# Array packing for the attention and low-rank feed-forward matmuls, with a new PSUM and SBUF layout for the second phase

A Trainium2 kernel in Tile, reviewed for correctness before it was run.

## The reference

~~~python
import numpy as np
import jax
import jax.numpy as jnp
def _softmax(x, axis=-1):
    return jax.nn.softmax(x, axis=axis)
def _gelu(x):
    return jax.nn.gelu(x, approximate=True)
def _silu(x):
    return jax.nn.silu(x)
def _sigmoid(x):
    return jax.nn.sigmoid(x)
def _layernorm(x, axis=-1, eps=1e-5):
    m = jnp.mean(x, axis=axis, keepdims=True)
    v = jnp.var(x, axis=axis, keepdims=True)
    return (x - m) / jnp.sqrt(v + eps)
def _scatter_add(tgt, idx, src, axis=0):
    return tgt.at[idx].add(src)
def _segment_sum(src, seg, n):
    return jax.ops.segment_sum(src, seg, n)
kernel_name = 'mk_conv_attn_hybrid_d2_conv_nchw384_bd3b13'
def setup_inputs(seed: int = 0):
    np.random.seed(seed)
    _w = jnp.asarray
    def _rec_inputs():
        import jax
        import jax.numpy as jnp
        _gk = jax.random.key(seed)
        x = -0.0005963 + 1.001 * jax.random.normal(jax.random.fold_in(_gk, 1), (8, 384, 32, 32), jnp.float32)
        return x
    x = _rec_inputs()
    def _L0_conv_setup():
        import jax, jax.numpy as jnp
        import numpy as np
        D_STATE = 16
        D_CONV = 4
        def rmsnorm(x, w, eps=1e-06):
            return x * jax.lax.rsqrt(jnp.mean(x * x, axis=-1, keepdims=True) + eps) * w
        def silu(x):
            return x * jax.nn.sigmoid(x)
        def mamba(x, in_proj_w, conv1d_w, conv1d_b, x_proj_w, dt_proj_w, dt_proj_b, A_log, D_param, out_proj_w):
            B, L, C = x.shape
            dt_rank = dt_proj_w.shape[1]
            xz = jnp.einsum('blc,ec->ble', x, in_proj_w)
            u, z = jnp.split(xz, 2, axis=-1)
            uc = jax.lax.conv_general_dilated(u.transpose(0, 2, 1), conv1d_w[:, None, :], (1,), [(D_CONV - 1, 0)], dimension_numbers=('NCH', 'OIH', 'NCH'), feature_group_count=C)
            u = silu((uc + conv1d_b[None, :, None]).transpose(0, 2, 1))
            x_dbl = jnp.einsum('blc,ec->ble', u, x_proj_w)
            dt, Bm, Cm = jnp.split(x_dbl, [dt_rank, dt_rank + D_STATE], axis=-1)
            delta = jax.nn.softplus(jnp.einsum('blr,dr->bld', dt, dt_proj_w) + dt_proj_b)
            A = -jnp.exp(A_log)
            deltaA = jnp.exp(delta[..., None] * A)
            deltaBu = (delta * u)[..., None] * Bm[:, :, None, :]
            def step(h, inp):
                dA, dBu, c = inp
                h = dA * h + dBu
                return (h, jnp.einsum('bdn,bn->bd', h, c))
            h0 = jnp.zeros((B, C, D_STATE), x.dtype)
            _, ys = jax.lax.scan(step, h0, (deltaA.transpose(1, 0, 2, 3), deltaBu.transpose(1, 0, 2, 3), Cm.transpose(1, 0, 2)))
            y = ys.transpose(1, 0, 2) + u * D_param
            y = y * silu(z)
            return jnp.einsum('bld,od->blo', y, out_proj_w)
        key = jax.random.key(seed)
        ks = jax.random.split(key, 10)
        B, C, H, W = (8, 384, 32, 32)
        dt_rank = 24
        s = 0.02
        f32 = jnp.float32
        return {'x': jax.random.normal(ks[0], (B, C, H, W), f32), 'norm_w': jnp.ones((C,), f32), 'in_proj_w': jax.random.normal(ks[1], (2 * C, C), f32) * s, 'conv1d_w': jax.random.normal(ks[2], (C, D_CONV), f32) * 0.2, 'conv1d_b': jnp.zeros((C,), f32), 'x_proj_w': jax.random.normal(ks[3], (dt_rank + 2 * D_STATE, C), f32) * s, 'dt_proj_w': jax.random.normal(ks[4], (C, dt_rank), f32) * 0.1, 'dt_proj_b': jax.random.uniform(ks[5], (C,), f32, -4.0, -2.0), 'A_log': jnp.log(jnp.tile(jnp.arange(1, D_STATE + 1, dtype=f32), (C, 1))), 'D_param': jnp.ones((C,), f32), 'out_proj_w': jax.random.normal(ks[6], (C, C), f32) * s, 'scale_mod': jnp.full((1,), 0.25, f32), 'dw_w': jax.random.normal(ks[7], (C, 3, 3), f32) * 0.1, 'dw_b': jnp.zeros((C,), f32), 'res_scale': jnp.full((1,), 0.5, f32)}
    _L0_conv_all = _L0_conv_setup()
    _L0_conv_in = {k: v for k, v in _L0_conv_all.items() if k in ('norm_w', 'in_proj_w', 'conv1d_w', 'conv1d_b', 'x_proj_w', 'dt_proj_w', 'dt_proj_b', 'A_log', 'D_param', 'out_proj_w', 'scale_mod', 'dw_w', 'dw_b', 'res_scale', )}
    del _L0_conv_all
    def _L1_attn_setup():
        import jax, jax.numpy as jnp
        import numpy as np
        B, T, C = (4, 2048, 384)
        NUM_HEADS, HEAD_SIZE = (6, 64)
        key = jax.random.key(seed)
        ks = jax.random.split(key, 6)
        s = 1.0 / np.sqrt(C)
        return {'x': jax.random.normal(ks[0], (B, T, C), dtype=jnp.float32), 'Wq': jax.random.normal(ks[1], (C, NUM_HEADS * HEAD_SIZE), dtype=jnp.float32) * s, 'bq': jnp.zeros((NUM_HEADS * HEAD_SIZE,), dtype=jnp.float32), 'Wk': jax.random.normal(ks[2], (C, NUM_HEADS * HEAD_SIZE), dtype=jnp.float32) * s, 'bk': jnp.zeros((NUM_HEADS * HEAD_SIZE,), dtype=jnp.float32), 'Wv': jax.random.normal(ks[3], (C, NUM_HEADS * HEAD_SIZE), dtype=jnp.float32) * s, 'bv': jnp.zeros((NUM_HEADS * HEAD_SIZE,), dtype=jnp.float32), 'Wo': jax.random.normal(ks[4], (NUM_HEADS * HEAD_SIZE, C), dtype=jnp.float32) * s, 'bo': jnp.zeros((C,), dtype=jnp.float32)}
    _L1_attn_all = _L1_attn_setup()
    _L1_attn_in = {k: v for k, v in _L1_attn_all.items() if k in ('Wq', 'bq', 'Wk', 'bk', 'Wv', 'bv', 'Wo', 'bo', )}
    del _L1_attn_all
    def _L1_ffn_setup():
        import jax, jax.numpy as jnp
        import numpy as np
        D_MODEL = 384
        D_FF = 1536
        key = jax.random.key(seed)
        k_x, k1, k2, k3, k4 = jax.random.split(key, 5)
        std = 0.02
        return {'x': jax.random.normal(k_x, (16, 2048, D_MODEL), dtype=jnp.float32), 'c_fc_1': std * jax.random.normal(k1, (1536, 32), dtype=jnp.float32), 'c_fc_2': std * jax.random.normal(k2, (1, 12), dtype=jnp.float32), 'c_proj_1': std * jax.random.normal(k3, (32, 1536), dtype=jnp.float32), 'c_proj_2': std * jax.random.normal(k4, (12, 1), dtype=jnp.float32)}
    _L1_ffn_all = _L1_ffn_setup()
    _L1_ffn_in = {k: v for k, v in _L1_ffn_all.items() if k in ('c_fc_1', 'c_fc_2', 'c_proj_1', 'c_proj_2', )}
    del _L1_ffn_all
    return {
        "x": x,
        "L0_conv_norm_w": _L0_conv_in["norm_w"],
        "L0_conv_in_proj_w": _L0_conv_in["in_proj_w"],
        "L0_conv_conv1d_w": _L0_conv_in["conv1d_w"],
        "L0_conv_conv1d_b": _L0_conv_in["conv1d_b"],
        "L0_conv_x_proj_w": _L0_conv_in["x_proj_w"],
        "L0_conv_dt_proj_w": _L0_conv_in["dt_proj_w"],
        "L0_conv_dt_proj_b": _L0_conv_in["dt_proj_b"],
        "L0_conv_A_log": _L0_conv_in["A_log"],
        "L0_conv_D_param": _L0_conv_in["D_param"],
        "L0_conv_out_proj_w": _L0_conv_in["out_proj_w"],
        "L0_conv_scale_mod": _L0_conv_in["scale_mod"],
        "L0_conv_dw_w": _L0_conv_in["dw_w"],
        "L0_conv_dw_b": _L0_conv_in["dw_b"],
        "L0_conv_res_scale": _L0_conv_in["res_scale"],
        "L1_attn_Wq": _L1_attn_in["Wq"],
        "L1_attn_bq": _L1_attn_in["bq"],
        "L1_attn_Wk": _L1_attn_in["Wk"],
        "L1_attn_bk": _L1_attn_in["bk"],
        "L1_attn_Wv": _L1_attn_in["Wv"],
        "L1_attn_bv": _L1_attn_in["bv"],
        "L1_attn_Wo": _L1_attn_in["Wo"],
        "L1_attn_bo": _L1_attn_in["bo"],
        "L1_ffn_c_fc_1": _L1_ffn_in["c_fc_1"],
        "L1_ffn_c_fc_2": _L1_ffn_in["c_fc_2"],
        "L1_ffn_c_proj_1": _L1_ffn_in["c_proj_1"],
        "L1_ffn_c_proj_2": _L1_ffn_in["c_proj_2"],
    }
def reference(x, L0_conv_norm_w, L0_conv_in_proj_w, L0_conv_conv1d_w, L0_conv_conv1d_b, L0_conv_x_proj_w, L0_conv_dt_proj_w, L0_conv_dt_proj_b, L0_conv_A_log, L0_conv_D_param, L0_conv_out_proj_w, L0_conv_scale_mod, L0_conv_dw_w, L0_conv_dw_b, L0_conv_res_scale, L1_attn_Wq, L1_attn_bq, L1_attn_Wk, L1_attn_bk, L1_attn_Wv, L1_attn_bv, L1_attn_Wo, L1_attn_bo, L1_ffn_c_fc_1, L1_ffn_c_fc_2, L1_ffn_c_proj_1, L1_ffn_c_proj_2):
    import jax
    import jax.numpy as jnp
    def _L0_conv_ref(x, norm_w, in_proj_w, conv1d_w, conv1d_b, x_proj_w, dt_proj_w, dt_proj_b, A_log, D_param, out_proj_w, scale_mod, dw_w, dw_b, res_scale):
        import jax, jax.numpy as jnp
        import numpy as np
        D_STATE = 16
        D_CONV = 4
        def rmsnorm(x, w, eps=1e-06):
            return x * jax.lax.rsqrt(jnp.mean(x * x, axis=-1, keepdims=True) + eps) * w
        def silu(x):
            return x * jax.nn.sigmoid(x)
        def mamba(x, in_proj_w, conv1d_w, conv1d_b, x_proj_w, dt_proj_w, dt_proj_b, A_log, D_param, out_proj_w):
            B, L, C = x.shape
            dt_rank = dt_proj_w.shape[1]
            xz = jnp.einsum('blc,ec->ble', x, in_proj_w)
            u, z = jnp.split(xz, 2, axis=-1)
            uc = jax.lax.conv_general_dilated(u.transpose(0, 2, 1), conv1d_w[:, None, :], (1,), [(D_CONV - 1, 0)], dimension_numbers=('NCH', 'OIH', 'NCH'), feature_group_count=C)
            u = silu((uc + conv1d_b[None, :, None]).transpose(0, 2, 1))
            x_dbl = jnp.einsum('blc,ec->ble', u, x_proj_w)
            dt, Bm, Cm = jnp.split(x_dbl, [dt_rank, dt_rank + D_STATE], axis=-1)
            delta = jax.nn.softplus(jnp.einsum('blr,dr->bld', dt, dt_proj_w) + dt_proj_b)
            A = -jnp.exp(A_log)
            deltaA = jnp.exp(delta[..., None] * A)
            deltaBu = (delta * u)[..., None] * Bm[:, :, None, :]
            def step(h, inp):
                dA, dBu, c = inp
                h = dA * h + dBu
                return (h, jnp.einsum('bdn,bn->bd', h, c))
            h0 = jnp.zeros((B, C, D_STATE), x.dtype)
            _, ys = jax.lax.scan(step, h0, (deltaA.transpose(1, 0, 2, 3), deltaBu.transpose(1, 0, 2, 3), Cm.transpose(1, 0, 2)))
            y = ys.transpose(1, 0, 2) + u * D_param
            y = y * silu(z)
            return jnp.einsum('bld,od->blo', y, out_proj_w)
        B, C, H, W = x.shape
        x_cl = x.transpose(0, 2, 3, 1)
        xn_cl = rmsnorm(x_cl, norm_w)
        x_norm = xn_cl.transpose(0, 3, 1, 2)
        x_flat = xn_cl.reshape(B, H * W, C)
        mparams = (in_proj_w, conv1d_w, conv1d_b, x_proj_w, dt_proj_w, dt_proj_b, A_log, D_param, out_proj_w)
        fwd = mamba(x_flat, *mparams)
        bwd = jnp.flip(mamba(jnp.flip(x_flat, axis=1), *mparams), axis=1)
        g = (fwd + bwd) * scale_mod
        global_feat = g.reshape(B, H, W, C).transpose(0, 3, 1, 2)
        conv = jax.lax.conv_general_dilated(x_norm, dw_w[:, None, :, :], (1, 1), [(1, 1), (1, 1)], dimension_numbers=('NCHW', 'OIHW', 'NCHW'), feature_group_count=C)
        local_feat = jax.nn.sigmoid(conv + dw_b[None, :, None, None]) * x_norm
        return x + res_scale * (global_feat + local_feat)
    def _L1_attn_ref(x, Wq, bq, Wk, bk, Wv, bv, Wo, bo):
        import jax, jax.numpy as jnp
        import numpy as np
        B, T, C = (4, 2048, 384)
        NUM_HEADS, HEAD_SIZE = (6, 64)
        b, t, c = x.shape
        h, d = (NUM_HEADS, HEAD_SIZE)
        q = (x @ Wq + bq).reshape(b, t, h, d)
        k = (x @ Wk + bk).reshape(b, t, h, d)
        v = (x @ Wv + bv).reshape(b, t, h, d)
        scores = jnp.einsum('bthd,bshd->bhts', q, k) / jnp.sqrt(jnp.float32(d))
        causal = jnp.tril(jnp.ones((t, t), dtype=bool))
        scores = jnp.where(causal, scores, -jnp.inf)
        weights = jax.nn.softmax(scores, axis=-1)
        ctx = jnp.einsum('bhts,bshd->bthd', weights, v).reshape(b, t, h * d)
        return ctx @ Wo + bo
    def _L1_ffn_ref(x, c_fc_1, c_fc_2, c_proj_1, c_proj_2):
        import jax, jax.numpy as jnp
        import numpy as np
        D_MODEL = 384
        D_FF = 1536
        w_fc = jnp.kron(c_fc_1, c_fc_2)
        w_proj = jnp.kron(c_proj_1, c_proj_2)
        h = x @ w_fc.T
        h = jax.nn.gelu(h, approximate=False)
        out = h @ w_proj.T
        return out
    def _gn(v, G=32, eps=1e-5):
        B_, C_, H_, W_ = v.shape
        g = v.reshape(B_, G, C_ // G, H_, W_)
        m = jnp.mean(g, axis=(2, 3, 4), keepdims=True)
        s = jnp.var(g, axis=(2, 3, 4), keepdims=True)
        return ((g - m) / jnp.sqrt(s + eps)).reshape(v.shape)
    def _ln_c(v, eps=1e-6):
        m = jnp.mean(v, axis=1, keepdims=True)
        s = jnp.var(v, axis=1, keepdims=True)
        return (v - m) / jnp.sqrt(s + eps)
    def _ln_t(v, eps=1e-5):
        m = jnp.mean(v, axis=-1, keepdims=True)
        s = jnp.var(v, axis=-1, keepdims=True)
        return (v - m) / jnp.sqrt(s + eps)
    def _to_tokens(v):
        B_, C_, H_, W_ = v.shape
        return v.reshape(B_, C_, H_ * W_).transpose(0, 2, 1)
    def _from_tokens(t, like):
        B_, C_, H_, W_ = like.shape
        return t.transpose(0, 2, 1).reshape(B_, C_, H_, W_)
    x = _L0_conv_ref(x, L0_conv_norm_w, L0_conv_in_proj_w, L0_conv_conv1d_w, L0_conv_conv1d_b, L0_conv_x_proj_w, L0_conv_dt_proj_w, L0_conv_dt_proj_b, L0_conv_A_log, L0_conv_D_param, L0_conv_out_proj_w, L0_conv_scale_mod, L0_conv_dw_w, L0_conv_dw_b, L0_conv_res_scale)
    t = _to_tokens(x)
    t = t + _L1_attn_ref(_ln_t(t), L1_attn_Wq, L1_attn_bq, L1_attn_Wk, L1_attn_bk, L1_attn_Wv, L1_attn_bv, L1_attn_Wo, L1_attn_bo)
    t = t + _L1_ffn_ref(_ln_t(t), L1_ffn_c_fc_1, L1_ffn_c_fc_2, L1_ffn_c_proj_1, L1_ffn_c_proj_2)
    x = _from_tokens(t, x)
    return x
_drawn_inputs = setup_inputs
def setup_inputs(seed=0):
    import zlib
    import numpy as np
    out = dict(_drawn_inputs(seed))
    spreads = {'L0_conv_norm_w': (1.0, 0.2),
     'L0_conv_conv1d_b': (0.0, 0.1),
     'L0_conv_D_param': (1.0, 0.2),
     'L0_conv_dw_b': (0.0, 0.1),
     'L1_attn_bq': (0.0, 0.1),
     'L1_attn_bk': (0.0, 0.1),
     'L1_attn_bv': (0.0, 0.1),
     'L1_attn_bo': (0.0, 0.1)}
    factors = {}
    for name, (base, spread) in spreads.items():
        noise = np.random.default_rng([zlib.crc32(name.encode()), seed]).standard_normal(out[name].shape)
        drawn = base * np.exp(spread * noise) if base else spread * noise
        out[name] = jnp.asarray(drawn.astype(out[name].dtype))
    for name, factor in factors.items():
        out[name] = (out[name] * factor).astype(out[name].dtype)
    return out
~~~

## The kernel before

This version passed the check below.

~~~python
from contextlib import ExitStack
import concourse.bass as bass
import concourse.tile as tile
from concourse import mybir
from concourse._compat import with_exitstack
from concourse.masks import make_causal_mask, make_identity
F32 = mybir.dt.float32
AF = mybir.ActivationFunctionType
ALU = mybir.AluOpType
AX = mybir.AxisListType
PSUM = bass.MemoryType.PSUM
DRAM = bass.MemoryType.DRAM
P = 128
B, C, H, W = 8, 384, 32, 32
L = H * W
CT = C // P
HALF = 512
NH = L // HALF
RH = HALF // W
NS = 16
RANK = 24
NG = 2
XD = RANK + 2 * NS
HEADS, HD = 6, 64
FF = 1536
FT = FF // P
KI, KO = 32, 12
COLS = {}
_n = 0
for _name, _w in (
    ("norm_w", 1), ("conv1d_b", 1), ("dt_b", 1), ("D", 1), ("dw_b", 1),
    ("bq", 1), ("bk", 1), ("bo", 1), ("fc2", 1),
    ("conv1d_w", 4), ("dw_w", 9), ("A_log", NS),
):
    COLS[_name] = (_n, _w)
    _n += _w
NCOL = _n
@with_exitstack
def conv_attn_hybrid_kernel(
    ctx: ExitStack,
    tc: tile.TileContext,
    x: bass.AP,
    chan: bass.AP,
    in_wT: bass.AP,
    xp_wT: bass.AP,
    dt_wT: bass.AP,
    out_wT: bass.AP,
    scale_mod: bass.AP,
    res_scale: bass.AP,
    Wq: bass.AP,
    Wk: bass.AP,
    Wv: bass.AP,
    bv: bass.AP,
    Wo: bass.AP,
    fc1T: bass.AP,
    proj1T: bass.AP,
    proj2: bass.AP,
    out: bass.AP,
):
    nc = tc.nc
    const = ctx.enter_context(tc.tile_pool(name="const", bufs=1))
    dram = ctx.enter_context(tc.tile_pool(name="dram", bufs=1, space=DRAM))
    ident = const.tile([P, P], F32, name="ident")
    make_identity(nc, ident)
    ones = const.tile([P, P], F32, name="ones")
    nc.gpsimd.memset(ones, 1.0)
    eps6 = const.tile([P, 1], F32, name="eps6")
    nc.gpsimd.memset(eps6, 1e-6)
    eps5 = const.tile([P, 1], F32, name="eps5")
    nc.gpsimd.memset(eps5, 1e-5)
    cv = const.tile([P, CT, NCOL], F32, name="cv")
    nc.sync.dma_start(cv, chan.rearrange("(c p) k -> p c k", p=P))
    def col(name, c, k=0):
        i = COLS[name][0] + k
        return cv[:, c, i : i + 1]
    x1d = [dram.tile([C, L], F32, name=f"x1d_{b}", tag=f"x1d_{b}") for b in range(B)]
    def mm(out_, lhsT, rhs, first, last):
        nc.tensor.matmul(out_, lhsT=lhsT, rhs=rhs, start=first, stop=last)
    def rsqrt_mean(dst, ssum, eps):
        nc.scalar.activation(dst, ssum, AF.Ln, bias=eps, scale=1.0 / C)
        nc.scalar.activation(dst, dst, AF.Exp, scale=-0.5)
    with ExitStack() as s0:
        w0 = s0.enter_context(tc.tile_pool(name="w0", bufs=1))
        big = s0.enter_context(tc.tile_pool(name="big", bufs=1))
        unit = s0.enter_context(tc.tile_pool(name="unit", bufs=2))
        tmp = s0.enter_context(tc.tile_pool(name="tmp", bufs=4))
        scan = s0.enter_context(tc.tile_pool(name="scan", bufs=3))
        dsc = s0.enter_context(tc.tile_pool(name="dsc", bufs=3, space=DRAM))
        psm = s0.enter_context(tc.tile_pool(name="psm", bufs=5, space=PSUM))
        psy = s0.enter_context(tc.tile_pool(name="psy", bufs=1, space=PSUM))
        w_in = w0.tile([P, CT, 2 * C], F32, name="w_in")
        nc.sync.dma_start(w_in, in_wT.rearrange("(c p) e -> p c e", p=P))
        w_xp = w0.tile([P, CT, XD], F32, name="w_xp")
        nc.sync.dma_start(w_xp, xp_wT.rearrange("(c p) e -> p c e", p=P))
        w_dt = w0.tile([RANK, C], F32, name="w_dt")
        nc.sync.dma_start(w_dt, dt_wT)
        w_out = w0.tile([P, CT, C], F32, name="w_out")
        nc.sync.dma_start(w_out, out_wT.rearrange("(c p) e -> p c e", p=P))
        res = w0.tile([P, 1], F32, name="res")
        nc.sync.dma_start(res, res_scale.partition_broadcast(P))
        rsm = w0.tile([P, 1], F32, name="rsm")
        nc.sync.dma_start(rsm, scale_mod.partition_broadcast(P))
        nc.vector.tensor_mul(rsm, rsm, res)
        nA = w0.tile([P, CT, NS], F32, name="nA")
        a0 = COLS["A_log"][0]
        nc.scalar.activation(nA, cv[:, :, a0 : a0 + NS], AF.Exp)
        nc.vector.tensor_scalar_mul(nA, nA, -1.0)
        dg1 = w0.tile([P, CT, 4, P], F32, name="dg1")
        dg2 = w0.tile([P, CT, 9, P], F32, name="dg2")
        for c in range(CT):
            for k in range(4):
                nc.vector.tensor_scalar_mul(dg1[:, c, k, :], ident, col("conv1d_w", c, k))
            for k in range(9):
                nc.gpsimd.tensor_scalar_mul(dg2[:, c, k, :], ident, col("dw_w", c, k))
        def t2k(name):
            return tmp.tile([P, HALF], F32, tag="t2k", name=name)
        def t6k(name):
            return tmp.tile([P, CT, HALF], F32, tag="t6k", name=name, bufs=3)
        def ps(name, rows=P):
            return psm.tile([rows, HALF], F32, tag="m", name=name)
        def rows(t, c, hf, dy=0, dx=0):
            return t[:, c, 1 + hf * RH + dy : 1 + hf * RH + dy + RH, 1 + dx : 1 + dx + W]
        def grid(t):
            return t.rearrange("p (r w) -> p r w", w=W)
        def prepare(b, xp, ur):
            nc.gpsimd.memset(xp[:, :, 0 : H + 2 : H + 1, :], 0.0)
            nc.gpsimd.memset(xp[:, :, 1 : H + 1, 0 : W + 2 : W + 1], 0.0)
            nc.gpsimd.memset(ur[:, :, 0:3], 0.0)
            nc.gpsimd.memset(ur[:, :, L + 3 : L + 6], 0.0)
            xb = x[b].rearrange("(c p) h w -> p c (h w)", p=P)
            for hf in range(NH):
                xt = t6k(f"xt_{b}_{hf}")
                nc.sync.dma_start(xt, xb[:, :, hf * HALF : (hf + 1) * HALF])
                pss = ps(f"pss_{b}_{hf}")
                for c in range(CT):
                    sq = t2k(f"sq_{b}_{hf}_{c}")
                    nc.gpsimd.tensor_mul(sq, xt[:, c, :], xt[:, c, :])
                    mm(pss, ones, sq, c == 0, c == CT - 1)
                yield
                rs = t2k(f"rs_{b}_{hf}")
                rsqrt_mean(rs, pss, eps6)
                for c in range(CT):
                    nc.vector.scalar_tensor_tensor(
                        rows(xp, c, hf), grid(xt[:, c, :]), col("norm_w", c), grid(rs),
                        ALU.mult, ALU.mult,
                    )
                yield
                for m in range(CT):
                    pu = ps(f"pu_{b}_{hf}_{m}")
                    for c in range(CT):
                        mm(grid(pu), w_in[:, c, m * P : (m + 1) * P], rows(xp, c, hf), c == 0, c == CT - 1)
                    nc.scalar.copy(ur[:, m, 3 + hf * HALF : 3 + (hf + 1) * HALF], pu)
                    yield
        def unit_tiles(b, d, hf):
            n = f"{b}_{d}_{hf}"
            u = unit.tile([P, CT, HALF], F32, tag="u", name=f"u_{n}")
            de = unit.tile([P, CT, HALF], F32, tag="de", name=f"de_{n}")
            du = unit.tile([P, CT, HALF], F32, tag="du", name=f"du_{n}")
            bcd = dsc.tile([2 * NS, HALF], F32, tag="bcd", name=f"bcd_{n}")
            return u, de, du, bcd
        def unit_inputs(b, d, hf, ur, tiles):
            n = f"{b}_{d}_{hf}"
            u, de, du, bcd = tiles
            xd = unit.tile([XD, HALF], F32, tag="xd", name=f"xd_{n}")
            for c in range(CT):
                pc = ps(f"pc_{n}_{c}")
                for k in range(4):
                    o = hf * HALF + (k if d == 0 else 6 - k)
                    mm(pc, dg1[:, c, k, :], ur[:, c, o : o + HALF], k == 0, k == 3)
                nc.scalar.activation(u[:, c, :], pc, AF.Identity, bias=col("conv1d_b", c))
                yield
            nc.scalar.activation(u, u, AF.Silu)
            yield
            px = ps(f"px_{n}", XD)
            for c in range(CT):
                mm(px, w_xp[:, c, :], u[:, c, :], c == 0, c == CT - 1)
            nc.vector.tensor_copy(xd, px)
            nc.sync.dma_start(bcd, xd[RANK:XD, :])
            yield
            e = t6k(f"e_{n}")
            for c in range(CT):
                pd = ps(f"pd_{n}_{c}")
                mm(pd, w_dt[:, c * P : (c + 1) * P], xd[0:RANK, :], True, True)
                nc.scalar.activation(e[:, c, :], pd, AF.Abs, bias=col("dt_b", c))
                nc.vector.tensor_scalar(de[:, c, :], pd, col("dt_b", c), 0.0, ALU.add, ALU.max)
            yield
            nc.scalar.activation(e, e, AF.Exp, scale=-1.0)
            ln = t6k(f"ln_{n}")
            nc.scalar.activation(ln, e, AF.Ln, bias=ones[:, 0:1])
            nc.vector.tensor_scalar(du, e, 1.0, 1.0, ALU.add, ALU.subtract)
            nc.gpsimd.tensor_sub(du, e, du)
            yield
            nc.gpsimd.tensor_add(de, de, du)
            nc.vector.tensor_add(de, de, ln)
            nc.vector.tensor_mul(du, de, u)
            yield
        def selective_scan(b, d, hf, first, inputs, state, ysb, step):
            n = f"{b}_{d}_{hf}"
            u, de, du, bcd = inputs
            rev = slice(None, None, -1) if d else slice(None)
            end = 0 if d else HALF - 1
            src = bcd.rearrange("(a n) t -> a n t", a=2)
            py = [psy.tile([P, HALF], F32, tag=f"y{c}", name=f"py_{n}_{c}") for c in range(CT)]
            for g in range(NS // NG):
                bc = scan.tile([P, 2, NG, HALF], F32, tag="bc", name=f"bc_{n}_{g}")
                nc.sync.dma_start(bc, src[:, g * NG : (g + 1) * NG, :].partition_broadcast(P))
                for c in range(CT):
                    dA = scan.tile([P, NG, HALF], F32, tag="dA", name=f"dA_{n}_{g}_{c}")
                    h = scan.tile([P, NG, HALF], F32, tag="h", name=f"h_{n}_{g}_{c}", bufs=4)
                    for j in range(NG):
                        s = g * NG + j
                        nc.scalar.activation(dA[:, j, :], de[:, c, :], AF.Exp, scale=nA[:, c, s : s + 1])
                    nc.gpsimd.tensor_mul(
                        h, du[:, c, :].unsqueeze(1).to_broadcast([P, NG, HALF]), bc[:, 0]
                    )
                    for j in range(NG):
                        s = g * NG + j
                        nc.vector.tensor_tensor_scan(
                            h[:, j, rev], dA[:, j, rev], h[:, j, rev],
                            0.0 if first else state[:, c, s : s + 1],
                            ALU.mult, ALU.add,
                        )
                    if first:
                        nc.scalar.copy(
                            state[:, c, g * NG : (g + 1) * NG],
                            h[:, :, end : end + 1].rearrange("p n o -> p (n o)"),
                        )
                    nc.vector.tensor_mul(h, h, bc[:, 1])
                    if c == 0:
                        nc.gpsimd.tensor_add(h[:, 0, :], h[:, 0, :], h[:, 1, :])
                        mm(py[c], ident, h[:, 0, :], g == 0, g == NS // NG - 1)
                    else:
                        mm(py[c], ident, h[:, 0, :], g == 0, False)
                        mm(py[c], ident, h[:, 1, :], False, g == NS // NG - 1)
                    step()
            for c in range(CT):
                if d == 0:
                    nc.vector.scalar_tensor_tensor(
                        ysb[:, c, :], u[:, c, :], col("D", c), py[c], ALU.mult, ALU.add
                    )
                else:
                    yb = t2k(f"yb_{n}_{c}")
                    nc.vector.scalar_tensor_tensor(yb, u[:, c, :], col("D", c), py[c], ALU.mult, ALU.add)
                    nc.gpsimd.tensor_add(ysb[:, c, :], ysb[:, c, :], yb)
        def close(b, hf, xp, ysb):
            n = f"{b}_{hf}"
            z = t6k(f"z_{n}")
            for m in range(CT):
                pz = ps(f"pz_{n}_{m}")
                for c in range(CT):
                    mm(grid(pz), w_in[:, c, C + m * P : C + (m + 1) * P], rows(xp, c, hf), c == 0, c == CT - 1)
                nc.scalar.copy(z[:, m, :], pz)
                yield
            nc.scalar.activation(z, z, AF.Silu)
            nc.vector.tensor_mul(ysb, ysb, z)
            lf = t6k(f"lf_{n}")
            for m in range(CT):
                pw = ps(f"pw_{n}_{m}")
                for k in range(9):
                    mm(grid(pw), dg2[:, m, k, :], rows(xp, m, hf, k // 3 - 1, k % 3 - 1), k == 0, k == 8)
                    if k % 3 == 2:
                        yield
                nc.scalar.activation(lf[:, m, :], pw, AF.Identity, bias=col("dw_b", m))
            nc.scalar.activation(lf, lf, AF.Sigmoid)
            yield
            for m in range(CT):
                xr = t2k(f"xr_{n}_{m}")
                nc.sync.dma_start(
                    xr, x[b, m * P : (m + 1) * P].rearrange("p h w -> p (h w)")[:, hf * HALF : (hf + 1) * HALF]
                )
                nc.vector.tensor_mul(grid(lf[:, m, :]), grid(lf[:, m, :]), rows(xp, m, hf))
                nc.vector.scalar_tensor_tensor(xr, lf[:, m, :], res, xr, ALU.mult, ALU.add)
                pg = ps(f"pg_{n}_{m}")
                for c in range(CT):
                    mm(pg, w_out[:, c, m * P : (m + 1) * P], ysb[:, c, :], c == 0, c == CT - 1)
                nc.vector.scalar_tensor_tensor(xr, pg, rsm, xr, ALU.mult, ALU.add)
                nc.sync.dma_start(x1d[b][m * P : (m + 1) * P, hf * HALF : (hf + 1) * HALF], xr)
                yield
        def image_tiles(b):
            xp = big.tile([P, CT, H + 2, W + 2], F32, tag="xp", name=f"xp_{b}", bufs=2)
            ur = big.tile([P, CT, L + 6], F32, tag="ur", name=f"ur_{b}")
            return xp, ur
        n_prepare, n_unit, n_close = 10, 8, 16
        n_steps = NS // NG * CT
        class Beside:
            def __init__(self):
                self.gens, self.total, self.done, self.steps = [], 0, 0, 0
            def add(self, gen, n):
                self.gens.append(gen)
                self.total += n
            def one(self):
                while self.gens:
                    try:
                        next(self.gens[0])
                        return
                    except StopIteration:
                        self.gens.pop(0)
            def step(self):
                self.steps += 1
                while self.done * n_steps < self.total * self.steps:
                    self.one()
                    self.done += 1
            def finish(self):
                while self.gens:
                    self.one()
        order = [(b, d, hf) for b in range(B) for d, hf in ((0, 0), (0, 1), (1, 1), (1, 0))]
        image = image_tiles(0)
        nxt = unit_tiles(*order[0])
        beside = Beside()
        beside.add(prepare(0, *image), n_prepare)
        beside.add(unit_inputs(*order[0], image[1], nxt), n_unit)
        beside.finish()
        waiting = None
        for i, (b, d, hf) in enumerate(order):
            cur = nxt
            beside = Beside()
            if waiting is not None:
                beside.add(waiting, n_close)
                waiting = None
            if i % 4 == 0:
                xp = image[0]
                ysb = [
                    big.tile([P, CT, HALF], F32, tag="ysb", name=f"ysb_{b}_{k}", bufs=2) for k in range(NH)
                ]
            if i % 2 == 0:
                state = unit.tile([P, CT, NS], F32, tag="state", name=f"state_{b}_{d}")
            if i + 1 < len(order):
                if i % 4 == 3:
                    image = image_tiles(b + 1)
                    beside.add(prepare(b + 1, *image), n_prepare)
                nxt = unit_tiles(*order[i + 1])
                beside.add(unit_inputs(*order[i + 1], image[1], nxt), n_unit)
            selective_scan(b, d, hf, i % 2 == 0, cur, state, ysb[hf], beside.step)
            beside.finish()
            if d == 1:
                waiting = close(b, hf, xp, ysb[hf])
        for _ in waiting:
            pass
    w1 = ctx.enter_context(tc.tile_pool(name="w1", bufs=1))
    tok = ctx.enter_context(tc.tile_pool(name="tok", bufs=2))
    att = ctx.enter_context(tc.tile_pool(name="att", bufs=2))
    sm = ctx.enter_context(tc.tile_pool(name="sm", bufs=6))
    pss_ = ctx.enter_context(tc.tile_pool(name="pss", bufs=2, space=PSUM))
    pst_ = ctx.enter_context(tc.tile_pool(name="pst", bufs=2, space=PSUM))
    psc_ = ctx.enter_context(tc.tile_pool(name="psc", bufs=2, space=PSUM))
    wts = {}
    for name, src in (("q", Wq), ("k", Wk), ("v", Wv), ("o", Wo)):
        wts[name] = w1.tile([P, CT, C], F32, name=f"w_{name}")
        nc.sync.dma_start(wts[name], src.rearrange("(c p) e -> p c e", p=P))
    bvb = w1.tile([P, C], F32, name="bvb")
    nc.sync.dma_start(bvb, bv.partition_broadcast(P))
    w_fc1 = w1.tile([KI, FF], F32, name="w_fc1")
    nc.sync.dma_start(w_fc1, fc1T)
    w_p1 = w1.tile([P, FT, KI], F32, name="w_p1")
    nc.sync.dma_start(w_p1, proj1T.rearrange("(f p) i -> p f i", p=P))
    neg = w1.tile([P, P], F32, name="neg")
    make_causal_mask(nc, neg, mask_val=-1e30)
    kr1 = w1.tile([P, CT, KI], F32, name="kr1")
    for c in range(CT):
        nc.vector.tensor_scalar_mul(kr1[:, c, :], ones[:, 0:KI], col("fc2", c))
    kr2 = w1.tile([KI, C], F32, name="kr2")
    nc.sync.dma_start(kr2, proj2.partition_broadcast(KI))
    nc.gpsimd.affine_select(
        kr1, kr1, pattern=[[P, CT], [-KO, KI]], compare_op=ALU.is_ge, fill=0.0, base=0, channel_multiplier=1
    )
    nc.gpsimd.affine_select(
        kr1, kr1, pattern=[[-P, CT], [KO, KI]], compare_op=ALU.is_ge, fill=0.0, base=KO - 1, channel_multiplier=-1
    )
    nc.gpsimd.affine_select(
        kr2, kr2, pattern=[[1, C]], compare_op=ALU.is_ge, fill=0.0, base=0, channel_multiplier=-KO
    )
    nc.gpsimd.affine_select(
        kr2, kr2, pattern=[[-1, C]], compare_op=ALU.is_ge, fill=0.0, base=KO - 1, channel_multiplier=KO
    )
    def wide(name, rows=P):
        return pss_.tile([rows, L], F32, tag="s", name=name)
    def halves():
        return [slice(hf * HALF, (hf + 1) * HALF) for hf in range(NH)]
    def layernorm(dst, src, n):
        pm = wide(f"pm_{n}")
        for hs in halves():
            for c in range(CT):
                mm(pm[:, hs], ones, src[:, c, hs], c == 0, c == CT - 1)
        for c in range(CT):
            nc.vector.scalar_tensor_tensor(dst[:, c, :], pm, -1.0 / C, src[:, c, :], ALU.mult, ALU.add)
        pv = wide(f"pv_{n}")
        sqs = []
        for c in range(CT):
            sq = att.tile([P, L], F32, tag="w4k", name=f"lsq_{n}_{c}", bufs=5)
            nc.scalar.activation(sq, dst[:, c, :], AF.Square)
            sqs.append(sq)
        for hs in halves():
            for c in range(CT):
                mm(pv[:, hs], ones, sqs[c][:, hs], c == 0, c == CT - 1)
        rs = att.tile([P, L], F32, tag="w4k", name=f"lrs_{n}", bufs=5)
        rsqrt_mean(rs, pv, eps5)
        for c in range(CT):
            nc.gpsimd.tensor_mul(dst[:, c, :], dst[:, c, :], rs)
    def start(b):
        x1 = tok.tile([P, CT, L], F32, tag="x1", name=f"x1_{b}")
        nc.sync.dma_start(x1, x1d[b].rearrange("(c p) t -> p c t", p=P))
        xn = tok.tile([P, CT, L], F32, tag="xn", name=f"xn_{b}")
        layernorm(xn, x1, f"a{b}")
        qT = tok.tile([P, CT, L], F32, tag="qT", name=f"qT_{b}", bufs=1)
        kT = tok.tile([P, CT, L], F32, tag="kT", name=f"kT_{b}", bufs=1)
        v = tok.tile([P, L // P, C], F32, tag="v", name=f"v_{b}", bufs=1)
        for m in range(CT):
            for w, dst in (("q", qT), ("k", kT)):
                pq = wide(f"p{w}_{b}_{m}")
                for hs in halves():
                    for c in range(CT):
                        mm(pq[:, hs], wts[w][:, c, m * P : (m + 1) * P], xn[:, c, hs], c == 0, c == CT - 1)
                if w == "q":
                    nc.vector.tensor_scalar(
                        dst[:, m, :], pq, col("bq", m), HD**-0.5, ALU.add, ALU.mult
                    )
                else:
                    nc.scalar.activation(dst[:, m, :], pq, AF.Identity, bias=col("bk", m))
        for t in range(L // P):
            pv = psc_.tile([P, HALF], F32, tag="c", name=f"pvv_{b}_{t}")
            for c in range(CT):
                mm(pv[:, 0:C], xn[:, c, t * P : (t + 1) * P], wts["v"][:, c, :], c == 0, c == CT - 1)
            nc.vector.tensor_add(v[:, t, :], pv[:, 0:C], bvb)
        return x1, qT, kT, v
    def attend(b, hp, hf, qT, kT, v, cT):
        pc = psc_.tile([P, HALF], F32, tag="c", name=f"pc_{b}_{hp}_{hf}")
        nq = HALF // P
        for hh in range(2):
            r = slice(hh * HD, (hh + 1) * HD)
            head = 2 * hp + hh
            n = f"{b}_{head}_{hf}"
            pT = att.tile([P, L // P, nq, P], F32, tag="pT", name=f"pT_{n}")
            for qi in range(nq):
                i = hf * nq + qi
                nk = (i + 1) * P
                s = wide(f"s_{n}_{qi}")
                for k0 in range(0, nk, HALF):
                    k1 = min(nk, k0 + HALF)
                    diag = k1 == nk
                    mm(s[:, k0:k1], qT[r, hp, i * P : nk], kT[r, hp, k0:k1], True, not diag)
                    if diag:
                        mm(s[:, i * P : nk], ident, neg, False, True)
                nmax = sm.tile([P, 1], F32, tag="nmax", name=f"nmax_{n}_{qi}")
                nc.vector.tensor_reduce(nmax, s[:, 0:nk], AX.X, ALU.max, negate=True)
                p = att.tile([P, L], F32, tag="w4k", name=f"p_{n}_{qi}", bufs=5)
                den = sm.tile([P, 1], F32, tag="den", name=f"den_{n}_{qi}")
                nc.scalar.activation(p[:, 0:nk], s[:, 0:nk], AF.Exp, bias=nmax, accum_out=den)
                nc.vector.reciprocal(den, den)
                nc.gpsimd.tensor_scalar(p[:, 0:nk], p[:, 0:nk], den, 1.0, ALU.mult, ALU.mult)
                for j0 in range(0, i + 1, 4):
                    j1 = min(i + 1, j0 + 4)
                    t = pst_.tile([P, 4, P], F32, tag="t", name=f"t_{n}_{qi}_{j0}")
                    for j in range(j0, j1):
                        nc.tensor.transpose(t[:, j - j0, :], p[:, j * P : (j + 1) * P], ident)
                    if j0 == 0:
                        nc.vector.tensor_copy(pT[:, j0:j1, qi, :], t[:, 0 : j1 - j0, :])
                    else:
                        nc.scalar.copy(pT[:, j0:j1, qi, :], t[:, 0 : j1 - j0, :])
            nj = (hf + 1) * nq
            for j in range(nj):
                q0 = max(0, j - hf * nq)
                mm(
                    pc[r, q0 * P : HALF],
                    v[:, j, head * HD : (head + 1) * HD],
                    pT[:, j, q0:nq, :].rearrange("p q t -> p (q t)"),
                    j == 0,
                    j == nj - 1,
                )
        nc.scalar.copy(cT[:, hp, hf * HALF : (hf + 1) * HALF], pc)
    def project(b, x1, cT):
        for m in range(CT):
            po = wide(f"po_{b}_{m}")
            for hs in halves():
                for c in range(CT):
                    mm(po[:, hs], wts["o"][:, c, m * P : (m + 1) * P], cT[:, c, hs], c == 0, c == CT - 1)
            nc.vector.scalar_tensor_tensor(x1[:, m, :], po, col("bo", m), x1[:, m, :], ALU.add, ALU.add)
    def feed_forward(b, x1):
        xn = tok.tile([P, CT, L], F32, tag="xn", name=f"xn2_{b}")
        layernorm(xn, x1, f"f{b}")
        y = att.tile([KI, L], F32, tag="y", name=f"y_{b}", bufs=1)
        py = wide(f"pyf_{b}", KI)
        for hs in halves():
            for c in range(CT):
                mm(py[:, hs], kr1[:, c, :], xn[:, c, hs], c == 0, c == CT - 1)
        nc.vector.tensor_copy(y, py)
        pz = [psc_.tile([KI, HALF], F32, tag="c", name=f"pzf_{b}_{hf}") for hf in range(NH)]
        for f in range(FT):
            ph = wide(f"ph_{b}_{f}")
            for hs in halves():
                mm(ph[:, hs], w_fc1[:, f * P : (f + 1) * P], y[:, hs], True, True)
            g = att.tile([P, L], F32, tag="w4k", name=f"g_{b}_{f}", bufs=5)
            nc.scalar.activation(g, ph, AF.Gelu)
            for hf, hs in enumerate(halves()):
                mm(pz[hf], w_p1[:, f, :], g[:, hs], f == 0, f == FT - 1)
        z = att.tile([KI, L], F32, tag="y", name=f"zf_{b}", bufs=1)
        for hf, hs in enumerate(halves()):
            nc.vector.tensor_copy(z[:, hs], pz[hf])
        ob = out[b].rearrange("(c p) h w -> c p (h w)", p=P)
        for m in range(CT):
            pe = wide(f"pe_{b}_{m}")
            for hs in halves():
                mm(pe[:, hs], kr2[:, m * P : (m + 1) * P], z[:, hs], True, True)
            nc.vector.tensor_add(x1[:, m, :], pe, x1[:, m, :])
            nc.sync.dma_start(ob[m], x1[:, m, :])
    for b in range(B):
        x1, qT, kT, v = start(b)
        cT = tok.tile([P, CT, L], F32, tag="xn", name=f"cT_{b}")
        for hp in range(HEADS // 2):
            for hf in range(NH):
                attend(b, hp, hf, qT, kT, v, cT)
        project(b, x1, cT)
        feed_forward(b, x1)
def _layout(i):
    import numpy as np
    g = {k: np.asarray(a) for k, a in i.items()}
    l0, at, ff = "L0_conv_", "L1_attn_", "L1_ffn_"
    cols = {
        "norm_w": g[l0 + "norm_w"],
        "conv1d_b": g[l0 + "conv1d_b"],
        "dt_b": g[l0 + "dt_proj_b"],
        "D": g[l0 + "D_param"],
        "dw_b": g[l0 + "dw_b"],
        "bq": g[at + "bq"],
        "bk": g[at + "bk"],
        "bo": g[at + "bo"],
        "fc2": np.tile(g[ff + "c_fc_2"].reshape(-1), KI),
        "conv1d_w": g[l0 + "conv1d_w"],
        "dw_w": g[l0 + "dw_w"].reshape(C, 9),
        "A_log": g[l0 + "A_log"],
    }
    chan = np.concatenate([cols[k].reshape(C, w) for k, (_, w) in COLS.items()], axis=1)
    return {
        "x": g["x"],
        "chan": chan,
        "in_wT": g[l0 + "in_proj_w"].T,
        "xp_wT": g[l0 + "x_proj_w"].T,
        "dt_wT": g[l0 + "dt_proj_w"].T,
        "out_wT": g[l0 + "out_proj_w"].T,
        "scale_mod": g[l0 + "scale_mod"],
        "res_scale": g[l0 + "res_scale"],
        "Wq": g[at + "Wq"],
        "Wk": g[at + "Wk"],
        "Wv": g[at + "Wv"],
        "bv": g[at + "bv"],
        "Wo": g[at + "Wo"],
        "fc1T": g[ff + "c_fc_1"].T,
        "proj1T": g[ff + "c_proj_1"].T,
        "proj2": np.tile(g[ff + "c_proj_2"].reshape(-1), KI),
    }
_OUT = ((B, C, H, W), "float32")
def kernel(**inputs):
    import numpy as np
    import concourse.bacc as bacc
    from concourse.bass_utils import run_bass_kernel_spmd
    nc = bacc.Bacc("TRN2", target_bir_lowering=False, num_devices=1)
    arrays, args = {}, []
    for name, a in _layout(inputs).items():
        a = np.ascontiguousarray(a)
        arrays[f"in_{name}"] = a
        args.append(nc.dram_tensor(f"in_{name}", a.shape, mybir.dt.from_np(a.dtype), kind="ExternalInput").ap())
    args.append(nc.dram_tensor("out_0", _OUT[0], mybir.dt.from_np(np.dtype(_OUT[1])), kind="ExternalOutput").ap())
    with tile.TileContext(nc) as tc:
        conv_attn_hybrid_kernel(tc, *args)
    r = run_bass_kernel_spmd(nc, [arrays], core_ids=[0])
    return r.results[0]["out_0"]
~~~

## The change

The change fills the PE array where the second phase used only part of it. Attention handles both heads of a 64-row pair together: their score matmuls sit in different row halves and write different banks, and their context matmuls sit in different column halves. The feed-forward replicates its 32-row factor four times, so that each of four 32-row groups takes its own slice of the hidden features, and the four partial sums are added by the final 128-row expansion. PSUM becomes three two-bank pair tiles plus two single banks.

~~~diff
--- before.py
+++ after.py
@@ -24,8 +24,9 @@
 HEADS, HD = 6, 64
 FF = 1536
 FT = FF // P
 KI, KO = 32, 12
+RG = P // KI
 COLS = {}
 _n = 0
 for _name, _w in (
     ("norm_w", 1), ("conv1d_b", 1), ("dt_b", 1), ("D", 1), ("dw_b", 1),
@@ -339,42 +340,46 @@
     w1 = ctx.enter_context(tc.tile_pool(name="w1", bufs=1))
     tok = ctx.enter_context(tc.tile_pool(name="tok", bufs=2))
     att = ctx.enter_context(tc.tile_pool(name="att", bufs=2))
     sm = ctx.enter_context(tc.tile_pool(name="sm", bufs=6))
-    pss_ = ctx.enter_context(tc.tile_pool(name="pss", bufs=2, space=PSUM))
-    pst_ = ctx.enter_context(tc.tile_pool(name="pst", bufs=2, space=PSUM))
+    psp_ = ctx.enter_context(tc.tile_pool(name="psp", bufs=3, space=PSUM))
     psc_ = ctx.enter_context(tc.tile_pool(name="psc", bufs=2, space=PSUM))
     wts = {}
     for name, src in (("q", Wq), ("k", Wk), ("v", Wv), ("o", Wo)):
         wts[name] = w1.tile([P, CT, C], F32, name=f"w_{name}")
         nc.sync.dma_start(wts[name], src.rearrange("(c p) e -> p c e", p=P))
     bvb = w1.tile([P, C], F32, name="bvb")
     nc.sync.dma_start(bvb, bv.partition_broadcast(P))
-    w_fc1 = w1.tile([KI, FF], F32, name="w_fc1")
-    nc.sync.dma_start(w_fc1, fc1T)
+    w_fc1 = w1.tile([P, FT // RG, P], F32, name="w_fc1")
+    for r in range(RG):
+        nc.sync.dma_start(
+            w_fc1[r * KI : (r + 1) * KI], fc1T.rearrange("i (a r e) -> r i a e", r=RG, e=P)[r]
+        )
     w_p1 = w1.tile([P, FT, KI], F32, name="w_p1")
     nc.sync.dma_start(w_p1, proj1T.rearrange("(f p) i -> p f i", p=P))
     neg = w1.tile([P, P], F32, name="neg")
     make_causal_mask(nc, neg, mask_val=-1e30)
-    kr1 = w1.tile([P, CT, KI], F32, name="kr1")
+    kr1 = w1.tile([P, CT, RG, KI], F32, name="kr1")
     for c in range(CT):
-        nc.vector.tensor_scalar_mul(kr1[:, c, :], ones[:, 0:KI], col("fc2", c))
-    kr2 = w1.tile([KI, C], F32, name="kr2")
-    nc.sync.dma_start(kr2, proj2.partition_broadcast(KI))
-    nc.gpsimd.affine_select(
-        kr1, kr1, pattern=[[P, CT], [-KO, KI]], compare_op=ALU.is_ge, fill=0.0, base=0, channel_multiplier=1
-    )
-    nc.gpsimd.affine_select(
-        kr1, kr1, pattern=[[-P, CT], [KO, KI]], compare_op=ALU.is_ge, fill=0.0, base=KO - 1, channel_multiplier=-1
-    )
-    nc.gpsimd.affine_select(
-        kr2, kr2, pattern=[[1, C]], compare_op=ALU.is_ge, fill=0.0, base=0, channel_multiplier=-KO
-    )
-    nc.gpsimd.affine_select(
-        kr2, kr2, pattern=[[-1, C]], compare_op=ALU.is_ge, fill=0.0, base=KO - 1, channel_multiplier=KO
-    )
-    def wide(name, rows=P):
-        return pss_.tile([rows, L], F32, tag="s", name=name)
+        nc.vector.tensor_scalar_mul(kr1[:, c], ones.rearrange("p (r i) -> p r i", i=KI), col("fc2", c))
+        for base, sign in ((c * P, 1), (KO - 1 - c * P, -1)):
+            nc.gpsimd.affine_select(
+                kr1[:, c], kr1[:, c], pattern=[[0, RG], [-sign * KO, KI]], compare_op=ALU.is_ge, fill=0.0,
+                base=base, channel_multiplier=sign,
+            )
+    kr2 = w1.tile([P, C], F32, name="kr2")
+    nc.sync.dma_start(kr2, proj2.partition_broadcast(P))
+    for r in range(RG):
+        k2 = kr2[r * KI : (r + 1) * KI]
+        for base, sign in ((0, 1), (KO - 1, -1)):
+            nc.gpsimd.affine_select(
+                k2, k2, pattern=[[sign, C]], compare_op=ALU.is_ge, fill=0.0, base=base,
+                channel_multiplier=-sign * KO,
+            )
+    def pair(name):
+        return psp_.tile([P, 2, HALF], F32, tag="s", name=name)
+    def wide(name):
+        return pair(name).rearrange("p a t -> p (a t)")
     def halves():
         return [slice(hf * HALF, (hf + 1) * HALF) for hf in range(NH)]
     def layernorm(dst, src, n):
         pm = wide(f"pm_{n}")
@@ -424,46 +429,63 @@
         return x1, qT, kT, v
     def attend(b, hp, hf, qT, kT, v, cT):
         pc = psc_.tile([P, HALF], F32, tag="c", name=f"pc_{b}_{hp}_{hf}")
         nq = HALF // P
-        for hh in range(2):
-            r = slice(hh * HD, (hh + 1) * HD)
-            head = 2 * hp + hh
-            n = f"{b}_{head}_{hf}"
-            pT = att.tile([P, L // P, nq, P], F32, tag="pT", name=f"pT_{n}")
-            for qi in range(nq):
-                i = hf * nq + qi
-                nk = (i + 1) * P
-                s = wide(f"s_{n}_{qi}")
-                for k0 in range(0, nk, HALF):
-                    k1 = min(nk, k0 + HALF)
-                    diag = k1 == nk
-                    mm(s[:, k0:k1], qT[r, hp, i * P : nk], kT[r, hp, k0:k1], True, not diag)
-                    if diag:
-                        mm(s[:, i * P : nk], ident, neg, False, True)
-                nmax = sm.tile([P, 1], F32, tag="nmax", name=f"nmax_{n}_{qi}")
-                nc.vector.tensor_reduce(nmax, s[:, 0:nk], AX.X, ALU.max, negate=True)
-                p = att.tile([P, L], F32, tag="w4k", name=f"p_{n}_{qi}", bufs=5)
-                den = sm.tile([P, 1], F32, tag="den", name=f"den_{n}_{qi}")
-                nc.scalar.activation(p[:, 0:nk], s[:, 0:nk], AF.Exp, bias=nmax, accum_out=den)
-                nc.vector.reciprocal(den, den)
-                nc.gpsimd.tensor_scalar(p[:, 0:nk], p[:, 0:nk], den, 1.0, ALU.mult, ALU.mult)
+        n = f"{b}_{hp}_{hf}"
+        top, bottom = slice(0, HD), slice(HD, P)
+        pT = att.tile([P, 2, (hf + 1) * nq, nq, P], F32, tag=f"pT{hf}", name=f"pT_{n}", bufs=1)
+        for qi in range(nq):
+            i = hf * nq + qi
+            nk = (i + 1) * P
+            segs = [(k0, min(nk, k0 + HALF)) for k0 in range(0, nk, HALF)]
+            ss = []
+            nmax = sm.tile([P, 2, 2], F32, tag="nmax", name=f"nmax_{n}_{qi}")
+            for g, (k0, k1) in enumerate(segs):
+                s = pair(f"s_{n}_{qi}_{g}")
+                ss.append(s)
+                diag = k1 == nk
+                for hh, r in enumerate((top, bottom)):
+                    mm(s[:, hh, 0 : k1 - k0], qT[r, hp, i * P : nk], kT[r, hp, k0:k1], True, not diag)
+                if diag:
+                    for k, rs in enumerate(((bottom, top), (top, bottom))):
+                        for hh, r in enumerate(rs):
+                            mm(s[:, hh, i * P - k0 : k1 - k0], ident[r, :], neg[r, :], False, k == 1)
+                nc.vector.tensor_reduce(nmax[:, g, :], s[:, :, 0 : k1 - k0], AX.X, ALU.max, negate=True)
+            if len(segs) > 1:
+                nc.vector.tensor_tensor(nmax[:, 0, :], nmax[:, 0, :], nmax[:, 1, :], ALU.min)
+            den = sm.tile([P, 2, 2], F32, tag="den", name=f"den_{n}_{qi}")
+            p = att.tile([P, 2, L], F32, tag="w8k", name=f"p_{n}_{qi}", bufs=2)
+            for hh in range(2):
+                for g, (k0, k1) in enumerate(segs):
+                    nc.scalar.activation(
+                        p[:, hh, k0:k1], ss[g][:, hh, 0 : k1 - k0], AF.Exp, bias=nmax[:, 0, hh : hh + 1],
+                        accum_out=den[:, g, hh : hh + 1],
+                    )
+            if len(segs) > 1:
+                nc.vector.tensor_add(den[:, 0, :], den[:, 0, :], den[:, 1, :])
+            nc.vector.reciprocal(den[:, 0, :], den[:, 0, :])
+            for hh in range(2):
+                nc.gpsimd.tensor_scalar(
+                    p[:, hh, 0:nk], p[:, hh, 0:nk], den[:, 0, hh : hh + 1], 1.0, ALU.mult, ALU.mult
+                )
                 for j0 in range(0, i + 1, 4):
                     j1 = min(i + 1, j0 + 4)
-                    t = pst_.tile([P, 4, P], F32, tag="t", name=f"t_{n}_{qi}_{j0}")
+                    t = psc_.tile([P, 4, P], F32, tag="c", name=f"t_{n}_{hh}_{qi}_{j0}")
                     for j in range(j0, j1):
-                        nc.tensor.transpose(t[:, j - j0, :], p[:, j * P : (j + 1) * P], ident)
+                        nc.tensor.transpose(t[:, j - j0, :], p[:, hh, j * P : (j + 1) * P], ident)
                     if j0 == 0:
-                        nc.vector.tensor_copy(pT[:, j0:j1, qi, :], t[:, 0 : j1 - j0, :])
+                        nc.vector.tensor_copy(pT[:, hh, j0:j1, qi, :], t[:, 0 : j1 - j0, :])
                     else:
-                        nc.scalar.copy(pT[:, j0:j1, qi, :], t[:, 0 : j1 - j0, :])
-            nj = (hf + 1) * nq
-            for j in range(nj):
-                q0 = max(0, j - hf * nq)
+                        nc.scalar.copy(pT[:, hh, j0:j1, qi, :], t[:, 0 : j1 - j0, :])
+        nj = (hf + 1) * nq
+        for j in range(nj):
+            q0 = max(0, j - hf * nq)
+            for hh, r in enumerate((top, bottom)):
+                head = 2 * hp + hh
                 mm(
                     pc[r, q0 * P : HALF],
                     v[:, j, head * HD : (head + 1) * HD],
-                    pT[:, j, q0:nq, :].rearrange("p q t -> p (q t)"),
+                    pT[:, hh, j, q0:nq, :].rearrange("p q t -> p (q t)"),
                     j == 0,
                     j == nj - 1,
                 )
         nc.scalar.copy(cT[:, hp, hf * HALF : (hf + 1) * HALF], pc)
@@ -476,26 +498,31 @@
             nc.vector.scalar_tensor_tensor(x1[:, m, :], po, col("bo", m), x1[:, m, :], ALU.add, ALU.add)
     def feed_forward(b, x1):
         xn = tok.tile([P, CT, L], F32, tag="xn", name=f"xn2_{b}")
         layernorm(xn, x1, f"f{b}")
-        y = att.tile([KI, L], F32, tag="y", name=f"y_{b}", bufs=1)
-        py = wide(f"pyf_{b}", KI)
+        y = att.tile([P, L], F32, tag="y", name=f"y_{b}", bufs=1)
+        py = wide(f"pyf_{b}")
         for hs in halves():
             for c in range(CT):
-                mm(py[:, hs], kr1[:, c, :], xn[:, c, hs], c == 0, c == CT - 1)
+                mm(py[:, hs], kr1[:, c].rearrange("p r i -> p (r i)"), xn[:, c, hs], c == 0, c == CT - 1)
         nc.vector.tensor_copy(y, py)
-        pz = [psc_.tile([KI, HALF], F32, tag="c", name=f"pzf_{b}_{hf}") for hf in range(NH)]
-        for f in range(FT):
-            ph = wide(f"ph_{b}_{f}")
-            for hs in halves():
-                mm(ph[:, hs], w_fc1[:, f * P : (f + 1) * P], y[:, hs], True, True)
-            g = att.tile([P, L], F32, tag="w4k", name=f"g_{b}_{f}", bufs=5)
-            nc.scalar.activation(g, ph, AF.Gelu)
-            for hf, hs in enumerate(halves()):
-                mm(pz[hf], w_p1[:, f, :], g[:, hs], f == 0, f == FT - 1)
-        z = att.tile([KI, L], F32, tag="y", name=f"zf_{b}", bufs=1)
+        z = att.tile([P, L], F32, tag="y2", name=f"zf_{b}", bufs=1)
         for hf, hs in enumerate(halves()):
-            nc.vector.tensor_copy(z[:, hs], pz[hf])
+            pz = psc_.tile([P, HALF], F32, tag="c", name=f"pzf_{b}_{hf}")
+            for a in range(FT // RG):
+                for r0 in range(0, RG, 2):
+                    ph = pair(f"ph_{b}_{hf}_{a}_{r0}")
+                    for r in (r0, r0 + 1):
+                        rows_ = slice(r * KI, (r + 1) * KI)
+                        mm(ph[:, r - r0, :], w_fc1[rows_, a, :], y[rows_, hs], True, True)
+                    g = att.tile([P, 2, HALF], F32, tag="w4k", name=f"g_{b}_{hf}_{a}_{r0}", bufs=5)
+                    nc.scalar.activation(g, ph, AF.Gelu)
+                    for r in (r0, r0 + 1):
+                        mm(
+                            pz[r * KI : (r + 1) * KI, :], w_p1[:, a * RG + r, :], g[:, r - r0, :], a == 0,
+                            a == FT // RG - 1,
+                        )
+            nc.vector.tensor_copy(z[:, hs], pz)
         ob = out[b].rearrange("(c p) h w -> c p (h w)", p=P)
         for m in range(CT):
             pe = wide(f"pe_{b}_{m}")
             for hs in halves():
~~~

## The check

The check is the build for the chip, then a run in the instruction-level simulator with its race detector on. The run must end, and the outputs must be finite and agree with the reference within bounds. The ways it can end:

A. it passes
B. a data race: two accesses to the same memory (SBUF, PSUM or DRAM) that nothing orders, a PSUM bank conflict among them
C. a semaphore race: a wait that different increments can meet, or an increment or clear that is not ordered with a wait and can change what the wait sees
D. deadlock or hang: instructions wait on each other for ever, whether the build finds the cycle, the simulator stops, or the run times out
E. NaN or inf turns up in an output or on the way
F. wrong values: finite, but they differ from the reference by more than the check allows
G. a read of memory that was never written or still holds another tile's data, or an access out of bounds
H. the build refuses the kernel: no space, an operand or instruction that the hardware rules do not allow, or a check of the builder such as low-precision accumulation
I. the chip stops the program with an error

## The review, before the run

**PSUM capacity and slots.** `psp` holds 3 tiles of two banks and `psc` holds 2 of one bank, which makes 8 of 8. In `attend`, at most two `pair` tiles are live per `qi` (`hf=1`), so three slots suffice. `pc` is declared before the `t` tiles of tag "c", but it is first written after them. Even if it took a slot early, one would be left for `t`. No slot cycle was found.

**Row tiles against banks.** The Trainium skill's PSUM page warns that different row tiles must not write one bank × quadrant at the same time. On a diagonal segment the order is top→b0, bottom→b1, bottom→b0, top→b1, top→b0, bottom→b1.
- Neighbours either share a row half or write different banks.
- Bottom→b0 queues behind bottom→b1, which has the same width as the first top→b0 and was issued after it.
- The later pairs follow the same chain.
- In the feed-forward, `ph[:, r - r0, :]` gives each row tile its own bank. That bank is reused only after the Gelu has read it.

**Interleaved accumulation groups.** `pc[r, ...]` now has two open groups in one bank, and `pz[r * KI : (r + 1) * KI, :]` has four. Each group owns whole 32-partition quadrants. The same page makes the start-flag clear per bank × written quadrants, so no group clears another's bits. Score banks b0 and b1 each get one start before their mask matmuls.

**Mask.** `ident[r, :]` with `neg[r, :]` gives rows 0–63 of the mask for top and rows 64–127 for bottom, and zero elsewhere. The sum is the full mask. Column offset `i * P - k0` is right for `i=4..7` with `k0=512`.

**Softmax over segments.**
- `nmax` holds negated maxima, so `ALU.min` combines them correctly.
- `den` sums per segment and is added before the reciprocal.
- With one segment, index 1 is neither written nor read.

**Uninitialised reads.** `pT[:, hh, j, qi, :]` is written for `j <= hf*nq + qi`. The reader starts at `q0 = max(0, j - hf * nq)`, which is the same triangle. Scores are read only up to `k1 - k0`.

**Feed-forward indices.**
- `"i (a r e) -> r i a e"` puts feature block `a*RG + r` at row group `r`, matching `w_p1[:, a * RG + r, :]`.
- `kr1` select, per `c`: `c*P + p - 12i >= 0` and `11 - c*P - p + 12i >= 0`, as before.
- `kr2` is replicated in four 32-partition blocks, so the K=128 matmul adds the partial sums. This needs `channel_multiplier` to count from the slice's first partition. If it did not, three blocks would be zeroed. With 0.02-scale factors the whole branch is about 1e-4 against an output of order one, so the check might not see it.

**SBUF, bytes per partition.** `w1` takes 26,624 and `tok` 86,016. `att` takes 94,208: w4k 20,480, pT0 16,384, pT1 32,768, w8k 16,384, y 4,096 and y2 4,096. With constants and `sm` the total is about 208,800. The unchanged first phase, which built, needs about 211,400. It fits.

**Reuse in flight.** `pT0` and `pT1` have one buffer each and alternate by `hf`. `w8k` has two, `y` and `z` have separate tags, and tile dependencies order reuse.

**Least trusted place.** `w_fc1[rows_, a, :]`, `y[rows_, hs]` and `pz[r * KI : ...]` reach start partition 96. The earlier kernel used only 0 and 64 for matmul operands, and no explicit tile position is passed. The skill's TensorE page lists 0/32/64/96 as legal starts for both row and column tiles, and reports four-row and sixteen-tile packings measured. A stricter builder default would make this a refusal. A smaller doubt is the zero-step `pattern=[[0, RG], ...]`, which is ordinary affine indexing.

Chances: A 0.61, B 0.06, C 0.01, D 0.03, E 0.01, F 0.05, G 0.02, H 0.20, I 0.01.

Forecast: A

## The result

The version failed with a data race.

~~~text
PsumBankConflict: PSUM bank conflict (core 0): PE WRITE(s_0_0_0_0_0_12788) and the earlier PE WRITE(s_0_0_0_0_0_12788) both use PSUM bank 2, partitions 0-31, and nothing orders them: the earlier instruction is PE instruction #2841 and engine PE is only synchronized with PE instructions through #2834. PSUM collision: two Tensor Engine matmuls from different row tiles (stationary operands at SBUF partitions 0 and 64, tiling mode 64x128) write the same PSUM bank quadrant (partitions 0-127 and 0-127) without ordering. The PE array runs different row tiles of one tiling mode concurrently; on trn2 this is NRT error 1004 (PSUM_COLLISION) at 4 or more fp32 columns per matmul and silently wrong sums at 1-2 columns. Order the two with a semaphore wait, or put them on different banks. (neuron-cc's scheduler fences such pairs, in a pass concourse does not run; Tile serializes the accesses to each PSUM bank.)
Prior Instruction I-12789 :  PE Matmult wait:S[Activation_49]>=2424 out=[dt.float32@s_0_0_0_0_0_12788_set:[[1024, 128], [1, 128]]] in=[dt.float32@kT_0_12694_set:[[3072, 64], [1, 128]], dt.float32@qT_0_12693_set:[[3072, 64], [1, 128]]] start_tensor_calc=True stop_tensor_calc=False tile_size=(64, 128) tile_position=(0, 0) 
Current Instruction I-12791 :  PE Matmult out=[dt.float32@s_0_0_0_0_0_12788_set:[[1024, 128], [1, 128]]] in=[dt.float32@neg_12636_set+8192:[[128, 64], [1, 128]], dt.float32@ident_60_set+8192:[[128, 64], [1, 128]]] start_tensor_calc=False stop_tensor_calc=False tile_size=(64, 128) tile_position=(64, 0) 
~~~

## The repair

A later version passed the same check. Against the failing version:

~~~diff
--- before.py
+++ after.py
@@ -446,9 +446,8 @@
                 for hh, r in enumerate((top, bottom)):
                     mm(s[:, hh, 0 : k1 - k0], qT[r, hp, i * P : nk], kT[r, hp, k0:k1], True, not diag)
                 if diag:
-                    for k, rs in enumerate(((bottom, top), (top, bottom))):
-                        for hh, r in enumerate(rs):
-                            mm(s[:, hh, i * P - k0 : k1 - k0], ident[r, :], neg[r, :], False, k == 1)
+                    for hh in range(2):
+                        mm(s[:, hh, i * P - k0 : k1 - k0], ident, neg, False, True)
                 nc.vector.tensor_reduce(nmax[:, g, :], s[:, :, 0 : k1 - k0], AX.X, ALU.max, negate=True)
             if len(segs) > 1:
                 nc.vector.tensor_tensor(nmax[:, 0, :], nmax[:, 0, :], nmax[:, 1, :], ALU.min)
~~~

## Why

**The two instructions.** The tile `s_0_0_0_0_0` is named by `f"s_{n}_{qi}_{g}"`, so it belongs to the first trip: `b`, `hp`, `hf`, `qi` and `g` all 0. There `i = 0`, `nk = 128` and `segs` is the single pair (0, 128), so `diag` is true.

The diagonal code issues six matmuls in this order, with b0 and b1 for the banks of `hh = 0` and `hh = 1`:

1. score, top rows → b0
2. score, bottom rows → b1
3. mask, bottom rows → b0
4. mask, top rows → b1
5. mask, top rows → b0
6. mask, bottom rows → b1

The prior instruction reads `kT_0` and `qT_0` on 64 partitions with no offset. It writes the start of the tile with `start_tensor_calc=True` and `tile_position=(0, 0)`, so it is number 1. The current one reads `neg` and `ident` at offset 8192 = 64 × 128, which is partition 64. It has both flags false and `tile_position=(64, 0)`. That is `k = 0`, `hh = 0`, number 3.

**The fault.** Numbers 1 and 3 sit in different row tiles of one tiling mode, 64x128, and write the same bank on all 128 partitions. The order of pairs that comes from

`for k, rs in enumerate(((bottom, top), (top, bottom))):`

sends a different row half to each bank each time. Four same-bank pairs cross row halves per diagonal segment: 1–3 and 3–5 on b0, 2–4 and 4–6 on b1. The tool stopped at the first.

No wait stands between them. The current instruction prints no wait, and PE is synchronized with PE only through #2834, while the earlier matmul is #2841. Number 2 lies between them and keeps the bottom rows busy, but it writes the other bank and the checker does not count it as ordering.

The message adds that Tile serializes the accesses to each PSUM bank. It plainly put no wait between these two; why not is not shown.

**The repair.** The two 64-row mask passes become one full matmul per bank:

`mm(s[:, hh, i * P - k0 : k1 - k0], ident, neg, False, True)`

Its stationary operand covers all 128 rows, so no bank of `s` is written by two different 64-row tiles any more. The top and bottom mask halves added up to `ident` times `neg`, so the values are the same. The last matmul in each bank still carries the stop flag.

This removes the conflicting pair and does not merely hide it from the check. A 64-row score matmul followed by a 128-row mask matmul in one bank also stood in the kernel before the change, and that passed. The message limits the hazard to row tiles of one tiling mode. How the silicon orders a 64-row tile against a full-array matmul is not shown beyond that.

**What has nothing to do with it.** The repair touches only these lines. The paired score matmuls, column-tiled `pc` and `pz`, four row groups in `ph`, operands at partition 96, merged pools and `kr1`/`kr2` masks all stayed and passed. The four row groups in `ph` escape this fault because the two tiles of each pair take separate banks, and a slot that comes round to another row group is written again after the Gelu has read it.

**Not settled.** No run shows whether matmuls 1 and 3 actually overlap in time on silicon, with number 2 between them.

## On a chip

Possibly; no run settles it. The Trainium skill's PSUM page says that writes from different row tiles of one mode into one bank and quadrant raise error 1004 at four or more fp32 columns, and these write 128; it leaves the synchronization to software. Whether this sequence, with another matmul in the bottom rows between the two, would overlap on a chip is not shown.

## The review in hindsight

The review reached the right lines, cited the right rule and wrote out the right order of six matmuls. It then closed the suspicion with "Bottom→b0 queues behind bottom→b1, which has the same width as the first top→b0 and was issued after it."

That is a timing argument: it takes queueing in one row half as ordering against the other row half. Nothing cited guarantees it. The page it relied on says that different row tiles cannot share a bank at the same time and that software must synchronize them. No wait was built between the two matmuls, and equal width is not one.

"Neighbours either share a row half or write different banks" is true, but only tests adjacent matmuls. The conflicting pairs are two apart. Listing the writers per bank instead, top, bottom, top for b0 and bottom, top, bottom for b1, shows the crossings before any run.

The place it trusted least, operands at partition 96, built and passed in the repaired version. Its treatment of `ph`, `pc` and `pz` held. B got 0.06 although the hazard had been named.

## What to carry to other kernels

When small-K matmuls are packed into row tiles, list for each PSUM bank every matmul that writes it and the start partition of its stationary operand. Two different row tiles of one tiling mode on one bank and quadrant need a semaphore wait or an explicit drain between them, or separate banks. An accumulation group that moves from one row half to the other counts, and program order or a matmul in between does not order them for the checker. Where a later term spans both halves, one full-height matmul removed the crossing of 64-row tiles here and passed the check; how the chip orders it against a 64-row tile is not shown.
